# Two-layer graph network with typed messages, edge attention, GRU updates and normalisation

A Trainium2 kernel in raw Bass, and a series of changes to it. Each change is traced through the code, then its result is given.

The kernel sorts 212500 edges by window of 128 nodes and walks them in 110 passes of 16 visits, four slots of four visits each. Within a phase SP loads records, Pool gathers or scatters rows by indirect DMA, VectorE or Pool builds one-hot selection matrices, PE multiplies into eight PSUM banks, and ScalarE copies most of the results out and evaluates Tanh and Exp. The phases follow one another: a per-type table, layer 0 sums and its GRU update, row building and placement, attention with a running maximum, and the layer 1 update. All ordering is by hand: `after` and `after2` turn slot and pass into a semaphore count with a chosen number of slots of slack, while `Chain` counts an engine's own instructions so that it can wait for them.

## The inputs

The reference program's inputs, by name, type and shape:

~~~text
x: float32 [12500, 64]
src: int32 [212500]
dst: int32 [212500]
edge_attr_16: float32 [212500, 16]
edge_type_8: int32 [212500]
L0_gnn_edge_matrix: float32 [8, 4096]
L0_gnn_w_ih: float32 [192, 64]
L0_gnn_w_hh: float32 [192, 64]
L0_gnn_b_ih: float32 [192]
L0_gnn_b_hh: float32 [192]
L1_gnn_W_att1: float32 [144, 144]
L1_gnn_b_att1: float32 [144]
L1_gnn_W_att2: float32 [1, 144]
L1_gnn_b_att2: float32 [1]
L1_gnn_W_lin: float32 [64, 64]
L1_gnn_b_lin: float32 [64]
L1_gnn_W_ih: float32 [192, 64]
L1_gnn_b_ih: float32 [192]
L1_gnn_W_hh: float32 [192, 64]
L1_gnn_b_hh: float32 [192]
~~~

## The kernel

This version passes the check below. Parts that the changes do not touch are left out, as marked.

~~~python
import concourse.bass as bass
from concourse import mybir
from contextlib import ExitStack
P = 128
N_NODES = 12500
N_EDGES = 212500
HID = 64
ATTR = 16
TYPES = 8
GATES = 3 * HID
H1 = 2 * HID + ATTR
BANK = 512
N_WIN = -(-N_NODES // P)
NW = 4 * -(-N_WIN // 4)
N_KEYS = NW
LAST_NODES = N_NODES - (N_WIN - 1) * P
COLS = 1664
SLOTS = P * COLS
TILES = SLOTS // P
LAST_COLS = N_EDGES - (P - 1) * COLS
N_PAD = SLOTS - N_EDGES
PAD_KEY = N_WIN * P
GV = 4
NS = 4
BODY = GV * NS
VISITS = BODY * -(-(-(-N_EDGES // P) + N_WIN - 1) // BODY)
LOOPS = VISITS // BODY
VCHUNK = VISITS // 4
HW = N_WIN - 1
ROW = 84
ROW_ONE = ATTR + HID
ROW_SRC = ROW_ONE + 1
REC = 4
BIG = float(1 << 20)
MASKED = 1.0e30
EPS = 1.0e-5
COUNT_LOOPS = N_KEYS // 2
PLACE_LOOPS = N_KEYS // 2
G_LOOPS = NW // 4
class Chain:
    def __init__(self, eng, sem):
        self.eng, self.sem = eng, sem
        self.base = self.k = self.i = self.per = 0
    def body(self, i, per):
        if not self.per:
            self.base += self.k
        self.i, self.per, self.k = i, per, 0
    def end_body(self):
        assert self.k == self.per, (self.k, self.per)
        self.k = 0
    def end_loop(self, n):
        self.base += n * self.per
        self.i = self.per = self.k = 0
    def do(self, ins):
        self.k += 1
        ins.then_inc(self.sem, 1)
        return self.base + self.i * self.per + self.k
    def need(self, mark):
        self.eng.wait_ge(self.sem, mark)
    def link(self, ins):
        self.need(self.do(ins))
def first(i):
    return isinstance(i, int) and i == 0
def build(nc, x, src, dst, attr, etype, edge_matrix, w_ih0, w_hh0, b_ih0, b_hh0,
          w_att1, b_att1, w_att2, b_att2, w_lin, b_lin, w_ih1, b_ih1, w_hh1, b_hh1, out):
    f32, i32, bf16, u16 = mybir.dt.float32, mybir.dt.int32, mybir.dt.bfloat16, mybir.dt.uint16
    ALU = mybir.AluOpType
    ACT = mybir.ActivationFunctionType
    AX = mybir.AxisListType
    ENG = mybir.EngineType
    ds = bass.ds
    ctx = ExitStack()
    def sb(name, shape, dt=f32):
        return ctx.enter_context(nc.sbuf_tensor(name, shape, dt))
    def sem(name):
        return ctx.enter_context(nc.semaphore(name))
    def sems(name, n):
        return [sem(f"{name}{j}") for j in range(n)]
    def dram(name, shape):
        return nc.dram_tensor(name, shape, f32, kind="Internal").ap()
    def regs(engine, tab, v, top):
        _, r = nc.values_load_multi_w_load_instructions(
            tab[0:1, ds(v, GV)], engines=(engine,), min_val=0, max_val=top,
            skip_runtime_bounds_check_because="the table's entries are bounded when it is made")
        return r
    def per_group(t, a):
        return t.unsqueeze(2).to_broadcast([P, GV, a])
    with ctx:
# ... lines 89 to 100 left out
        RING = 9700
# ... lines 102 to 110 left out
        AT = sb("AT", [HID, TYPES * HID])
# ... lines 112 to 127 left out
        def part(t, n, limit):
            at[0] += n
            assert at[0] <= limit, at[0]
            return t[:, at[0] - n:at[0]]
# ... lines 132 to 147 left out
        def groups(t, n, k):
            return part(t, n * GV * k, RING).rearrange("p (s u k) -> p s u k", s=n, u=GV)
        def marks(n=NS):
            return part(ring, n * GV, RING).rearrange("p (s u) -> p s u", s=n)
        t_h1 = ring[:, t0 + 2 * P + 2 * BANK:t0 + 3 * P + 2 * BANK].rearrange("p (s n) -> p s n", s=2)
        at[0] = 0
        A_D = groups(ring, NS, P)
# ... lines 155 to 158 left out
        B_D = groups(ring, NS, P)
        B_DT = groups(ring, NS, P)
# ... lines 161 to 168 left out
        C_S = groups(ring, NS, P)
        C_MK = groups(ring, NS, P)
        C_ST = groups(ring, NS, P)
        C_V = groups(ring, NS, ROW)
        C_VT = part(ring, GV * P, RING)[0:ATTR + HID, :].rearrange("p (u n) -> p u n", u=GV)
        C_W = groups(ring, 2, HID + 1)
# ... lines 175 to 177 left out
        G_T = part(ring, 8 * P, RING)[0:HID + 1, :].rearrange("p (s u n) -> p s u n", s=2, u=4)
        G_mT = part(ring, 4 * P, RING)[0:HID + 1, :].rearrange("p (s u n) -> p s u n", s=2, u=2)
        def pairs(n):
            return part(ring, 4 * n, RING).rearrange("p (s u n) -> p s u n", s=2, u=2)
# ... lines 182 to 188 left out
        bank = [ctx.enter_context(nc.psum_tensor(f"bank{j}", [P, BANK], f32)) for j in range(8)]
        def four(b, k):
            return b[:, 0:4 * k].rearrange("p (u k) -> p u k", u=4)
        def two(b, k):
            return b[:, 0:2 * k].rearrange("p (u k) -> p u k", u=2)
# ... lines 194 to 219 left out
        N_CONST = 7
        def turn(eng, name):
            eng.sem_inc(turns[name], 1)
        jobs = []
# ... lines 224 to 231 left out
        WR = ATTR + HID
        raw = [ring[0:m, WR * j:WR * j + c] for j, (_, m, c, _) in enumerate(jobs)]
        N_WDMA = len(jobs) + len(biases) + 2
# ... lines 235 to 238 left out
        def tile_of(t, r):
            return t[ds(r, 1), :, :].rearrange("a p k -> (a p) k")
        def run_ticks(eng, tick, ch=None, steps=None):
            def body(i, slots, alive):
                for s in slots:
                    tick(i, s, {k: ((s - k) % NS, i if s >= k else i - 1) for k in range(4) if alive(s, k)})
            def straight(i, slots, alive):
                body(i, slots, alive)
                if ch:
                    ch.base, ch.k = ch.base + ch.k, 0
# ... lines 249 to 253 left out
            with eng.Fori(2, LOOPS) as i:
                if ch:
                    ch.body(i, per)
                body(i, range(NS), lambda s, k: True)
                if ch:
                    ch.end_body()
            if ch:
                ch.end_loop(LOOPS)
            straight(LOOPS, range(3), lambda s, k: s < k)
        def loop(eng, n, body, start=0):
            if start == 0:
                body(0)
                start = 1
            with eng.Fori(start, n) as i:
                body(i)
        def after(eng, s, t, j, back=0, slots=NS, incs=1):
            v = j * slots + (t + 1 - back)
            if not (isinstance(v, int) and v < 1):
                eng.wait_ge(s, v * incs)
        def after2(eng, s, t, j, back=0, incs=1):
            after(eng, s, t, j, back, 2, incs)
        @block.sync
        def _(sp):
# ... lines 277 to 286 left out
            for b, t in biases:
                sp.dma_start(t[HID:HID + 1, :], b.rearrange("(a n) -> a n", a=1)).then_inc(s_w, 16)
            sp.dma_start(w2bc[:, :], w_att2[0:1, :].to_broadcast([P, H1])).then_inc(s_w, 16)
            sp.dma_start(b2bc[:, :], b_att2.rearrange("(a n) -> a n", a=1).to_broadcast([P, 1])).then_inc(s_w, 16)
            sp.dma_start(attr_d[0:N_EDGES, :].rearrange("(a b) k -> a (b k)", a=500),
# ... lines 292 to 298 left out
            def store_table(i):
                for s in range(2):
                    after2(sp, t_cp, s, i)
                    sp.dma_start(tile_of(table_w, i * 2 + s), t_out[:, s, :]).then_inc(t_st[s], 16)
            loop(sp, NW // 2, store_table)
            sp.wait_ge(s_recA, 16)
            sp.wait_ge(s_vtab, 1)
            def load_recA(i):
                for s in range(NS):
                    r = regs(ENG.SP, wtile, i * BODY + s * GV, TILES - 1)
                    after(sp, a_mm, s, i, NS)
                    for u in range(GV):
                        sp.dma_start(A_rec[:, s, u, :], tile_of(recA_t, r[u])).then_inc(a_rec[s], 16)
            loop(sp, LOOPS, load_recA)
            sp.wait_ge(s_kB, 1)
            sp.dma_start(recB.rearrange("(p c) k -> p (c k)", p=P), kB_flat).then_inc(s_recB, 16)
# ... lines 315 to 320 left out
            def load_recB(i):
                for s in range(NS):
                    r = regs(ENG.SP, wtile, i * BODY + s * GV, TILES - 1)
                    if not first(i):
                        sp.wait_ge(b_sc[s], 16 * GV * i)
                    for u in range(GV):
                        sp.dma_start(B_rec[:, s, u, :], tile_of(recB_t, r[u])).then_inc(b_in[s], 16)
                        sp.dma_start(B_row[:, s, u, 0:ATTR], tile_of(attr_t, r[u])).then_inc(b_in[s], 16)
            loop(sp, LOOPS, load_recB)
            sp.wait_ge(b_sent, 1)
            sp.wait_ge(b_padout, 32)
            sp.wait_ge(s_vtab, 2)
            def load_rows(i):
                for s in range(NS):
                    r = regs(ENG.SP, wtile, i * BODY + s * GV, TILES - 1)
                    after(sp, c_W, s, i, NS)
                    for u in range(GV):
                        sp.dma_start(C_V[:, s, u, :], tile_of(rows_t, r[u])).then_inc(c_in[s], 16)
            loop(sp, LOOPS, load_rows)
            sp.wait_ge(n_x, 2 * G_LOOPS)
            sp.dma_start(out[0:whole, :].rearrange("(w p) f -> p w f", p=P), xs[:, 0:N_WIN - 1, :]).then_inc(s_final, 16)
# ... lines 342 to 344 left out
        def _(pool):
# ... lines 346 to 355 left out
                            pattern=[[-1, P]], channel_multiplier=1).then_inc(s_const, 1)
            pool.wait_ge(s_const, 2)
            g.affine_select(out=tri[:, :], in_=ones[:, :], compare_op=ALU.is_gt, fill=0.0, base=0,
                            pattern=[[1, P]], channel_multiplier=-1).then_inc(s_const, 1)
            pool.wait_ge(s_wcopied, len(jobs))
            g.iota(iota_v, pattern=[[1, VISITS]], base=0, channel_multiplier=0,
                   allow_small_or_imprecise_dtypes=True).then_inc(s_iotav, 1)
            pool.wait_ge(s_h, 1)
            def copy_h(i):
                for s in range(2):
                    after2(pool, t_T, s, i, 2)
                    turn(pool, "pool")
                    g.tensor_copy(t_h1[:, s, :], h[:, ds(i * 2 + s, 1), :].rearrange("p a k -> p (a k)")).then_inc(t_h, 1)
            loop(pool, NW // 2, copy_h)
            for s in range(2):
                pool.wait_ge(t_st[s], 16 * (NW // 2))
            pool.wait_ge(s_vtab, 1)
            def gather(i):
                for s in range(NS):
                    after(pool, a_mm, s, i, NS)
                    pool.wait_ge(a_rec[s], 16 * GV * (i + 1))
                    turn(pool, "pool")
                    for u in range(GV):
                        g.indirect_dma_start(
                            out=A_g[:, s, u, :], out_offset=None, in_=table[:, :],
                            in_offset=bass.IndirectOffsetOnAxis(ap=A_rec[:, s, u, 1:2].bitcast(i32), axis=0)).then_inc(a_g[s], 16)
            loop(pool, LOOPS, gather)
            pool.wait_ge(a_done, 1)
            pool.wait_ge(g_ones, 1)
            def copy_in(i):
                for s in range(2):
                    w = ds(i * 4 + s * 2, 2)
                    after2(pool, g_T, s, i, 2)
                    turn(pool, "pool")
                    g.tensor_copy(G_in[:, s, 0:2, :], acc[:, w, 0:HID]).then_inc(g_in, 1)
                    g.tensor_copy(G_in[:, s, 2:4, :], h[:, w, :]).then_inc(g_in, 1)
            loop(pool, G_LOOPS, copy_in)
            pool.wait_ge(b_padout, 32)
            def send(i):
                for s in range(NS):
                    pool.wait_ge(b_in[s], 32 * GV * (i + 1))
                    after(pool, b_row, s, i)
                    after(pool, b_pos, s, i, incs=2)
                    turn(pool, "pool")
                    for u in range(GV):
                        g.indirect_dma_start(
                            out=rows_d[:, :], out_offset=bass.IndirectOffsetOnAxis(ap=B_pos[:, s, u:u + 1], axis=0),
                            in_=B_row[:, s, u, :], in_offset=None, bounds_check=SLOTS - 1, oob_is_err=False).then_inc(b_sc[s], 16)
            loop(pool, LOOPS, send)
            for s in range(NS):
                pool.wait_ge(b_sc[s], 16 * GV * LOOPS)
            g.iota(iota_v, pattern=[[1, VISITS]], base=0, channel_multiplier=0,
                   allow_small_or_imprecise_dtypes=True).then_inc(s_iotav, 1)
            pool.sem_inc(b_sent, 1)
            pool.wait_ge(s_vtab, 2)
            pool.wait_ge(c_init, 1)
            def tick(i, s, stages):
                if 0 in stages:
                    after(pool, c_kl, s, i)
                    after(pool, c_ag, s, i, NS)
                    turn(pool, "pool")
                    for u in range(GV):
                        m = g.tensor_scalar(C_S[:, s, u, :], iota[:, :], C_kl[:, s, u:u + 1], None, ALU.is_equal)
                        if u < GV - 1:
                            ch.do(m)
                    m.then_inc(c_S, 1)
                    after(pool, c_MKt, s, i, NS)
                    after(pool, c_S, s, i)
                    turn(pool, "pool")
                    g.tensor_scalar(C_MK[:, s, :, :], C_S[:, s, :, :], -1.0, MASKED, ALU.add, ALU.mult).then_inc(c_nb, 1)
                if 3 in stages:
# ... lines 427 to 431 left out
                if 2 in stages:
# ... lines 433 to 437 left out
                    for u in range(GV):
                        turn(pool, "pool")
                        ch.link(g.tensor_copy(C_mo[:, t, u:u + 1], mrun[:, ds(r[u], 1)]))
                        turn(pool, "pool")
                        ch.link(g.tensor_scalar(C_mn[:, t, u:u + 1], C_mo[:, t, u:u + 1], C_tm[:, t, u:u + 1], None, ALU.max))
                        turn(pool, "pool")
                        m = g.tensor_copy(mrun[:, ds(r[u], 1)], C_mn[:, t, u:u + 1])
                        if u < GV - 1:
                            ch.link(m)
# ... lines 447 to 451 left out
            def copy_h1(i):
                for s in range(2):
                    after2(pool, n_T, s, i, 2)
                    turn(pool, "pool")
                    g.tensor_copy(G_in[:, s, 2:4, :], h[:, ds(i * 4 + s * 2, 2), :]).then_inc(n_in, 1)
            loop(pool, G_LOOPS, copy_h1)
        @block.scalar
        def _(act):
            a = nc.scalar
            act.wait_ge(s_wT, len(jobs))
            for j, (_, m, c, wT) in enumerate(jobs):
                a.copy(wT, bank[j // 4][0:c, (j % 4) * P:(j % 4) * P + m]).then_inc(s_wcopied, 1)
            act.wait_ge(s_const, N_CONST)
            act.wait_ge(s_var, 1)
            a.activation(small[:, NW:2 * NW], small[:, 0:NW], ACT.Sqrt, bias=eps_t[:, :]).then_inc(s_std, 1)
            def table_copies(i):
                for s in range(2):
                    after2(act, t_T, s, i)
                    after2(act, t_mm, s, i, 2)
                    a.copy(t_hT[:, s, :], bank[s][0:HID, 0:P]).then_inc(t_Tc, 1)
                    after2(act, t_mm, s, i)
                    if not first(i):
                        act.wait_ge(t_st[s], 16 * i)
                    a.copy(t_out[:, s, :], bank[2 + s][:, :]).then_inc(t_cp, 1)
            loop(act, NW // 2, table_copies)
            act.wait_ge(g_ones, 1)
            def update0(i):
                for s in range(2):
                    after2(act, g_T, s, i)
                    after2(act, g_mm, s, i, 2)
                    a.copy(G_T[0:HID, s, :, :], four(bank[s], P)[0:HID]).then_inc(g_Tc, 1)
                    after2(act, g_mm, s, i)
                    after2(act, g_x, s, i, 2)
                    a.activation(G_t[:, s, :, :], two(bank[2 + s], 4 * HID)[:, :, 0:2 * HID], ACT.Tanh, scale=0.5).then_inc(g_t, 1)
                    after2(act, g_v, s, i)
                    a.activation(G_n[:, s, :, :], G_v[:, s, :, :], ACT.Tanh).then_inc(g_n, 1)
            loop(act, G_LOOPS, update0)
            act.wait_ge(s_var, 2)
            a.activation(small[:, NW:2 * NW], small[:, 0:NW], ACT.Sqrt, bias=eps_t[:, :]).then_inc(s_std, 1)
            act.wait_ge(s_recB, 16)
            act.wait_ge(b_pad, 5)
            def rows(i, with_table):
                if with_table:
                    act.wait_ge(b_pT, i + 1)
                    if not first(i):
                        act.wait_ge(b_pmm, i)
                    a.copy(B_hT[0:HID, :], bank[4][0:HID, 2 * P:3 * P]).then_inc(b_pTc, 1)
                for s in range(NS):
                    after(act, b_DT, s, i)
                    after(act, b_hr, s, i, NS)
                    a.copy(B_DT[:, s, :, :], four(bank[s], P)).then_inc(b_DTc, 1)
                    after(act, b_hr, s, i)
                    if not first(i):
                        act.wait_ge(b_sc[s], 16 * GV * i)
                    a.copy(B_row[:, s, :, ATTR:ATTR + HID], four(bank[4 + s], HID)).then_inc(b_row, 1)
                    if with_table and s == 0:
                        act.wait_ge(b_pmm, i + 1)
                        a.copy(p_tab[:, ds(i, 1), :], bank[5][:, 2 * P:2 * P + H1].unsqueeze(1)).then_inc(b_pcp, 1)
            loop(act, NW, lambda i: rows(i, True))
            with act.Fori(NW, LOOPS) as i:
                rows(i, False)
            act.wait_ge(s_vtab, 2)
            def tick(i, s, stages):
                if 0 in stages:
                    after(act, c_St, s, i)
                    after(act, c_mg, s, i, NS)
                    a.copy(C_ST[:, s, :, :], four(bank[0], P)).then_inc(c_STc, 1)
                if 3 in stages:
                    t, j = stages[3]
                    after(act, c_d, t, j)
                    after(act, c_W, t, j, NS)
                    a.activation(C_p[:, t, :], C_d[:, t, :], ACT.Exp).then_inc(c_p, 1)
                if 0 in stages:
                    after(act, c_Vt, s, i)
                    after(act, c_pre, s, i, 1)
                    a.copy(C_VT, four(bank[1], P)[0:ATTR + HID]).then_inc(c_VTc, 1)
                if 2 in stages:
                    t, j = stages[2]
# ... lines 530 to 534 left out
            def update1(i):
                for s in range(2):
                    after2(act, n_T, s, i)
                    after2(act, n_mm, s, i, 2)
                    a.copy(G_T[0:HID + 1, s, 0:2, :], four(bank[s], P)[0:HID + 1, 0:2]).then_inc(n_Tc, 1)
                    a.copy(G_T[0:HID, s, 2:4, :], four(bank[s], P)[0:HID, 2:4]).then_inc(n_Tc, 1)
                    after2(act, n_ms, s, i)
                    after2(act, n_x, s, i, 2)
                    a.copy(G_m[:, s, :, :], two(bank[4 + s], HID)).then_inc(n_msc, 1)
                    a.copy(G_mT[0:HID, s, :, :], two(bank[4 + s][:, 2 * P:4 * P], P)[0:HID]).then_inc(n_msc, 1)
                    after2(act, n_mm, s, i)
                    a.activation(G_t[:, s, :, :], two(bank[2 + s], 4 * HID)[:, :, 0:2 * HID], ACT.Tanh, scale=0.5).then_inc(n_t, 1)
# ... lines 547 to 550 left out
        def _(pe):
# ... lines 552 to 559 left out
            def make_table(i):
                for s in range(2):
                    after2(pe, t_Tc, s, i, 2)
                    after2(pe, t_h, s, i)
                    turn(pe, "pe")
                    tr(bank[s][0:HID, 0:P], t_h1[:, s, :], ident[:, :]).then_inc(t_T, 1)
                for s in range(2):
                    after2(pe, t_Tc, s, i)
                    after2(pe, t_cp, s, i, 2)
                    mm(bank[2 + s][:, :], t_hT[:, s, :], AT[:, :], start=True, stop=True).then_inc(t_mm, 1)
            loop(pe, NW // 2, make_table)
            def visit_counts(k):
                pe.wait_ge(s_cnt, k + 1)
                mm(bank[4][:, 0:N_KEYS], ones[:, :], cnt[:, :], start=True, stop=True)
                mm(bank[4][:, P:P + N_KEYS], tri[:, :], cnt[:, :], start=True, stop=True)
                mm(bank[4][0:N_KEYS, 2 * P:2 * P + 1], cnt[:, :], ones[:, 0:1], start=True, stop=True).then_inc(s_tot, 1)
            def visit_tables(k):
                K = N_KEYS
                pe.wait_ge(s_cc, k + 1)
                mm(bank[5][0:K, 0:1], tri[0:K, 0:K], cc[k][0:K, :], start=True, stop=True).then_inc(s_start, 1)
                pe.wait_ge(s_nt, k + 1)
                mm(bank[5][0:K, 1:2], tri[0:K, 0:K], nt[0:K, :], start=True, stop=True).then_inc(s_vstart, 1)
                pe.wait_ge(s_off, k + 1)
                mm(bank[5][0:HW, 2:3], ident[0:N_WIN, 1:N_WIN], off[0:N_WIN, :], start=True, stop=True).then_inc(s_shift, 1)
                pe.wait_ge(s_vmask, k + 1)
                for q in range(4):
                    m = vmask[0:HW, q * VCHUNK:(q + 1) * VCHUNK]
                    mm(bank[q][:, 0:VCHUNK], ones[0:HW, :], m, start=True, stop=True)
                    last = mm(bank[4 + q][:, 0:VCHUNK], dbc[0:HW, :], m, start=True, stop=True)
                last.then_inc(s_vsum, 1)
            pe.wait_ge(t_cp, NW)
            visit_counts(0)
            visit_tables(0)
            pe.wait_ge(s_vtab, 1)
            pe.wait_ge(a_zero, 1)
            def sums0(i):
                for s in range(NS):
                    after(pe, a_D, s, i)
                    if not first(i):
                        pe.wait_ge(a_acc, BODY * (i - 1) + GV * (s + 1))
                    pe.wait_ge(a_g[s], 16 * GV * (i + 1))
                    for u in range(GV):
                        last = mm(bank[s][:, u * HID:(u + 1) * HID], A_D[:, s, u, :], A_g[:, s, u, :], start=True, stop=True)
                    last.then_inc(a_mm, 1)
            loop(pe, COUNT_LOOPS, sums0)
            visit_counts(1)
            with pe.Fori(COUNT_LOOPS, LOOPS) as i:
                sums0(i)
            pe.wait_ge(a_done, 1)
            pe.wait_ge(g_ones, 1)
            def update0(i):
                for s in range(2):
                    after2(pe, g_Tc, s, i, 2)
                    after2(pe, g_in, s, i, incs=2)
                    turn(pe, "pe")
                    for u in range(4):
                        last = tr(bank[s][0:HID, u * P:(u + 1) * P], G_in[:, s, u, :], ident[:, :])
                    last.then_inc(g_T, 1)
                for s in range(2):
                    after2(pe, g_Tc, s, i)
                    after2(pe, g_x, s, i, 2)
                    for u in range(2):
                        b = bank[2 + s][:, u * 4 * HID:(u + 1) * 4 * HID]
                        mm(b[:, 0:GATES], G_T[:, s, u, :], wih0T[:, :], start=True, stop=False)
                        mm(b[:, 0:2 * HID], G_T[:, s, 2 + u, :], whh0T[:, 0:2 * HID], start=False, stop=False)
                        last = mm(b[:, GATES:4 * HID], G_T[:, s, 2 + u, :], whh0T[:, 2 * HID:GATES], start=False, stop=True)
                    last.then_inc(g_mm, 1)
            loop(pe, G_LOOPS, update0)
            pe.wait_ge(s_h, 2)
            pe.wait_ge(b_pad, 5)
            def rows(i, with_table):
                if with_table:
                    after(pe, b_row, 0, i, NS)
                    pe.wait_ge(b_hc, i + 1)
                    turn(pe, "pe")
                    tr(bank[4][0:HID, 2 * P:3 * P], B_h, ident[:, :]).then_inc(b_pT, 1)
                for s in range(NS):
                    r = regs(ENG.PE, wwin, i * BODY + s * GV, N_WIN - 1)
                    after(pe, b_D, s, i)
                    after(pe, b_DTc, s, i, NS)
                    for u in range(GV):
                        last = tr(bank[s][:, u * P:(u + 1) * P], B_D[:, s, u, :], ident[:, :])
                    last.then_inc(b_DT, 1)
                    after(pe, b_DTc, s, i)
                    after(pe, b_row, s, i, NS)
                    if with_table and s < 2:
                        pe.wait_ge((b_pTc, b_pcp)[s], i + 1)
                    for u in range(GV):
                        last = mm(bank[4 + s][:, u * HID:(u + 1) * HID], B_DT[:, s, u, :],
                                  h[:, ds(r[u], 1), :].rearrange("p a k -> p (a k)"), start=True, stop=True)
                    last.then_inc(b_hr, 1)
                    if with_table and s == 0:
                        after(pe, b_row, 1, i, NS)
                        mm(bank[5][:, 2 * P:2 * P + H1], B_hT[:, :], waT[:, :], start=True, stop=True).then_inc(b_pmm, 1)
            loop(pe, NW, lambda i: rows(i, True))
            with pe.Fori(NW, LOOPS) as i:
                rows(i, False)
            pe.wait_ge(b_row, NS * LOOPS)
            pe.wait_ge(b_pcp, NW)
            visit_tables(1)
            pe.wait_ge(s_vtab, 2)
            def tick(i, s, stages):
                if 3 in stages:
                    t, j = stages[3]
                    after(pe, c_mn, t, j)
                    after(pe, c_d, t, j, 1)
                    for u in range(GV):
                        last = mm(bank[5][:, u:u + 1], C_ST[:, t, u, :], C_mn[:, t, u:u + 1], start=True, stop=True)
                    last.then_inc(c_mg, 1)
                if 0 in stages:
                    after(pe, c_S, s, i)
# ... lines 671 to 679 left out
                if 1 in stages:
# ... lines 681 to 685 left out
                    for u in range(GV):
                        b = bank[2 + u // 2][:, (u % 2) * H1:(u % 2 + 1) * H1]
                        mm(b, C_ST[:, t, u, :], p_tab[:, ds(r[u], 1), :].rearrange("p a k -> p (a k)"), start=True, stop=False)
                        last = mm(b, C_VT[:, u, :], wv[:, :], start=False, stop=True)
                    last.then_inc(c_pre, 1)
# ... lines 691 to 706 left out
            pe.wait_ge(n_ones, 1)
            def update1(i):
                for s in range(2):
                    after2(pe, n_c, s, i)
                    after2(pe, n_Tc, s, i, 2, incs=2)
                    after2(pe, n_in, s, i)
                    turn(pe, "pe")
                    for u in range(2):
                        tr(bank[s][0:HID + 1, u * P:(u + 1) * P], G_c[:, s, u, :], ident[:, :])
                        last = tr(bank[s][0:HID, (2 + u) * P:(3 + u) * P], G_in[:, s, 2 + u, :], ident[:, :])
                    last.then_inc(n_T, 1)
                for s in range(2):
                    after2(pe, n_Tc, s, i, incs=2)
                    after2(pe, n_msc, s, i, 2, incs=2)
                    for u in range(2):
                        mm(bank[4 + s][:, u * HID:(u + 1) * HID], G_T[:, s, u, :], wlinT[:, :], start=True, stop=True)
                        last = mm(bank[4 + s][0:HID, (2 + u) * P:(3 + u) * P], wlinT[:, :], G_T[:, s, u, :], start=True, stop=True)
                    last.then_inc(n_ms, 1)
                    after2(pe, n_msc, s, i, incs=2)
                    after2(pe, n_x, s, i, 2)
                    for u in range(2):
                        b = bank[2 + s][:, u * 4 * HID:(u + 1) * 4 * HID]
                        mm(b[:, 0:GATES], G_T[:, s, 2 + u, :], wih1T[:, :], start=True, stop=False)
                        mm(b[:, 0:2 * HID], G_mT[:, s, u, :], whh1T[:, 0:2 * HID], start=False, stop=False)
                        last = mm(b[:, GATES:4 * HID], G_mT[:, s, u, :], whh1T[:, 2 * HID:GATES], start=False, stop=True)
                    last.then_inc(n_mm, 1)
            loop(pe, G_LOOPS, update1)
        @block.vector
        def _(dve):
            v = nc.vector
            ch = Chain(dve, own["dve"])
            lo = P - 32
            for t, val in ((dst_i, PAD_KEY), (src_i, PAD_KEY), (typ_i, 0)):
                v.memset(t[lo:P, LAST_COLS:COLS], val).then_inc(s_padded, 1)
            v.memset(xs[:, N_WIN - 1:NW, :], 0.0).then_inc(s_padded, 1)
            dve.wait_ge(s_ids, 96)
            dve.wait_ge(s_padded, 4)
# ... lines 744 to 747 left out
            def normalise(k):
# ... lines 749 to 751 left out
                def bc(t):
                    return t.unsqueeze(2).to_broadcast([P, NW, HID])
                ch.link(v.tensor_reduce(mean, xs[:, :, :], AX.X, ALU.add))
                ch.link(v.tensor_scalar(mean, mean, 1.0 / HID, None, ALU.mult))
# ... lines 756 to 765 left out
            def count(w):
                ch.link(v.tensor_scalar(mask, win, iota[:, ds(w, 1)], None, ALU.is_equal, ALU.add, accum_out=cnt[:, ds(w, 1)]))
            dve.wait_ge(s_const, N_CONST)
            with dve.Fori(0, N_KEYS // 2) as i:
                ch.body(i, 2)
                count(i * 2)
                count(i * 2 + 1)
                ch.end_body()
            ch.end_loop(N_KEYS // 2)
            dve.sem_inc(s_cnt, 1)
            K = N_KEYS
            def totals(k):
                dve.wait_ge(s_tot, k + 1)
                v.tensor_copy(cc[k][0:K, :], bank[4][0:K, 2 * P:2 * P + 1]).then_inc(s_cc, 1)
                if k == 1:
                    tot, incl = small[:, 3 * P:3 * P + K], small[:, 2 * P:2 * P + K]
                    ch.link(v.tensor_copy(tot, bank[4][:, 0:K]))
                    ch.link(v.tensor_tensor_scan(incl, tot, tot, 0.0, ALU.add, ALU.max))
                    ch.link(v.tensor_tensor(incl, incl, tot, ALU.subtract))
                    ch.link(v.tensor_tensor(place0[:, :], incl, bank[4][:, P:P + K], ALU.add))
            def visit_table(k):
# ... lines 787 to 810 left out
                for q in range(4):
                    c = slice(q * VCHUNK, (q + 1) * VCHUNK)
                    ch.do(v.tensor_scalar(wbase[:, c], bank[q][:, 0:VCHUNK], float(P), None, ALU.mult))
                    ch.do(v.tensor_copy(wwin[0:1, c], bank[q][0:1, 0:VCHUNK]))
                    ch.link(v.tensor_tensor(iota_v[0:1, c], iota_v[0:1, c], bank[4 + q][0:1, 0:VCHUNK], ALU.add))
                    ch.link(v.tensor_scalar(wtile[0:1, c], iota_v[0:1, c], float(TILES - 1), None, ALU.min))
# ... lines 817 to 829 left out
            def place(w):
                ch.link(v.tensor_scalar(mask, win, iota[:, ds(w, 1)], None, ALU.is_equal))
                ch.link(v.tensor_tensor_scan(scan, mask, mask, place0[:, ds(w, 1)], ALU.add, ALU.max))
                turn(dve, "dve")
                ch.link(v.copy_predicated(kB[:, :, 2], mask.bitcast(u16), scan))
            def sums0(i, extra, steps):
                ch.body(i, NS + steps)
                for s in range(NS):
                    r = regs(ENG.DVE, wwin, i * BODY + s * GV, N_WIN - 1)
                    dve.wait_ge(a_rec[s], 16 * GV * (i + 1))
                    after(dve, a_mm, s, i, NS)
                    ch.link(v.tensor_tensor(A_kl[:, s, :], A_rec[:, s, :, 0], wbase[:, ds(i * BODY + s * GV, GV)], ALU.subtract))
                    v.tensor_tensor(A_D[:, s, :, :], iota[:, :].unsqueeze(1).to_broadcast([P, GV, P]),
                                    per_group(A_kl[:, s, :], P), ALU.is_equal).then_inc(a_D, 1)
# ... lines 844 to 868 left out
            v.tensor_scalar(kB[:, :, 2], kB[:, :, 2], -1.0, None, ALU.add).then_inc(s_kB, 1)
            dve.wait_ge(a_acc, LOOPS * BODY)
            dve.sem_inc(a_done, 1)
            v.memset(G_T[HID:HID + 1, :, :, :], 1.0).then_inc(g_ones, 1)
            def gru(i, s, sT, sV, sN, hid):
                b = two(bank[2 + s], 4 * HID)
                after2(dve, sT, s, i)
                ch.link(v.scalar_tensor_tensor(G_u[:, s, :, :], G_t[:, s, :, 0:HID], 1.0, b[:, :, GATES:4 * HID], ALU.add, ALU.mult))
                v.scalar_tensor_tensor(G_v[:, s, :, :], G_u[:, s, :, :], 0.5, b[:, :, 2 * HID:GATES], ALU.mult, ALU.add).then_inc(sV, 1)
                after2(dve, sN, s, i)
                ch.link(v.tensor_tensor(G_d[:, s, :, :], hid, G_n[:, s, :, :], ALU.subtract))
                ch.link(v.scalar_tensor_tensor(G_e[:, s, :, :], G_t[:, s, :, HID:2 * HID], 1.0, G_d[:, s, :, :], ALU.add, ALU.mult))
                ch.link(v.scalar_tensor_tensor(G_d[:, s, :, :], G_e[:, s, :, :], 0.5, G_n[:, s, :, :], ALU.mult, ALU.add))
            def update0(i):
                ch.body(i, 8)
                for s in range(2):
                    w = ds(i * 4 + s * 2, 2)
                    gru(i, s, g_t, g_v, g_n, h[:, w, :])
                    v.tensor_tensor(xs[:, w, :], xs[:, w, :], G_d[:, s, :, :], ALU.add).then_inc(g_x, 1)
                ch.end_body()
# ... lines 889 to 898 left out
            v.memset(padrows[:, :, ROW_SRC], float(PAD_KEY)).then_inc(b_pad, 1)
            def rows(i, with_table=False):
                ch.body(i, 3 * NS)
                if with_table:
                    if not first(i):
                        dve.wait_ge(b_pT, i)
                    v.tensor_copy(B_h, h[:, ds(i, 1), :].rearrange("p a k -> p (a k)")).then_inc(b_hc, 1)
                for s in range(NS):
                    dve.wait_ge(b_in[s], 32 * GV * (i + 1))
                    v.tensor_tensor(B_kl[:, s, :], B_rec[:, s, :, 0], wbase[:, ds(i * BODY + s * GV, GV)], ALU.subtract).then_inc(b_kl, 1)
                    after(dve, b_kl, s, i)
                    after(dve, b_DT, s, i, NS)
                    v.tensor_tensor(B_D[:, s, :, :], iota[:, :].unsqueeze(1).to_broadcast([P, GV, P]),
                                    per_group(B_kl[:, s, :], P), ALU.is_equal).then_inc(b_D, 1)
                    ch.link(v.tensor_scalar(B_ge[:, s, :], B_kl[:, s, :], 0.0, None, ALU.is_ge))
                    ch.link(v.scalar_tensor_tensor(B_in[:, s, :], B_kl[:, s, :], float(P), B_ge[:, s, :], ALU.is_lt, ALU.mult))
                    ch.link(v.scalar_tensor_tensor(B_sh[:, s, :], B_rec[:, s, :, 2], -BIG, B_in[:, s, :], ALU.add, ALU.mult))
                    if not first(i):
                        dve.wait_ge(b_sc[s], 16 * GV * i)
                    v.tensor_copy(B_row[:, s, :, ROW_SRC], B_rec[:, s, :, 1]).then_inc(b_pos, 1)
                    v.tensor_scalar(B_pos[:, s, :], B_sh[:, s, :], BIG, None, ALU.add).then_inc(b_pos, 1)
                ch.end_body()
# ... lines 921 to 929 left out
            def tick(i, s, stages):
                if 0 in stages:
                    dve.wait_ge(c_in[s], 16 * GV * (i + 1))
                    after(dve, c_S, s, i, NS)
                    v.tensor_tensor(C_kl[:, s, :], C_V[:, s, :, ROW_SRC], wbase[:, ds(i * BODY + s * GV, GV)], ALU.subtract).then_inc(c_kl, 1)
                if 3 in stages:
                    t, j = stages[3]
# ... lines 937 to 975 left out
            run_ticks(dve, tick, ch, {3: 1 + GV - 1, 1: 2 * (GV - 1) + 1})
            dve.wait_ge(c_acc, NS * LOOPS)
            v.memset(G_T[HID:HID + 1, :, 2:4, :], 1.0).then_inc(n_ones, 1)
            ch.link(v.memset(G_mT[HID:HID + 1, :, :, :], 1.0))
# ... lines 980 to 1000 left out
_INS = ['x', 'src', 'dst', 'edge_attr_16', 'edge_type_8', 'L0_gnn_edge_matrix', 'L0_gnn_w_ih', 'L0_gnn_w_hh',
        'L0_gnn_b_ih', 'L0_gnn_b_hh', 'L1_gnn_W_att1', 'L1_gnn_b_att1', 'L1_gnn_W_att2', 'L1_gnn_b_att2',
        'L1_gnn_W_lin', 'L1_gnn_b_lin', 'L1_gnn_W_ih', 'L1_gnn_b_ih', 'L1_gnn_W_hh', 'L1_gnn_b_hh']
_OUTS = [((12500, 64), 'float32')]
def kernel(**inputs):
# ... lines 1006 to 1011 left out
    for name in _INS:
        a = _np.ascontiguousarray(inputs[name])
        arrays[f"in_{name}_dram"] = a
        args.append(nc.dram_tensor(f"in_{name}_dram", a.shape, _mybir.dt.from_np(a.dtype), kind="ExternalInput").ap())
    for i, (shape, dtype) in enumerate(_OUTS):
        dt = _mybir.dt.from_np(_np.dtype(dtype))
        args.append(nc.dram_tensor(f"out_{i}_dram", shape, dt, kind="ExternalOutput").ap())
# ... lines 1019 to 1022 left out
~~~

## The check

Each version is built for the chip and then run in the instruction-level simulator with its race detector on. The run must end, and the outputs must be finite and agree with the reference within bounds. A version can fail by a data race (a PSUM bank conflict among them), a semaphore race, a deadlock, NaN or inf, wrong values, a read of memory that it has not written, or a refusal by the build. The simulator fills memory that was never written with NaN and refuses most reads of bytes that still belong to an earlier tile.

## Change 1, to the kernel above

~~~diff
--- before.py
+++ after.py
@@ -504,9 +504,9 @@
                     if not first(i):
                         act.wait_ge(b_sc[s], 16 * GV * i)
                     a.copy(B_row[:, s, :, ATTR:ATTR + HID], four(bank[4 + s], HID)).then_inc(b_row, 1)
-                    if with_table and s == 0:
-                        act.wait_ge(b_pmm, i + 1)
-                        a.copy(p_tab[:, ds(i, 1), :], bank[5][:, 2 * P:2 * P + H1].unsqueeze(1)).then_inc(b_pcp, 1)
+                if with_table:
+                    act.wait_ge(b_pmm, i + 1)
+                    a.copy(p_tab[:, ds(i, 1), :], bank[5][:, 2 * P:2 * P + H1].unsqueeze(1)).then_inc(b_pcp, 1)
             loop(act, NW, lambda i: rows(i, True))
             with act.Fori(NW, LOOPS) as i:
                 rows(i, False)
@@ -587,7 +587,6 @@
                     mm(bank[q][:, 0:VCHUNK], ones[0:HW, :], m, start=True, stop=True)
                     last = mm(bank[4 + q][:, 0:VCHUNK], dbc[0:HW, :], m, start=True, stop=True)
                 last.then_inc(s_vsum, 1)
-            pe.wait_ge(t_cp, NW)
             visit_counts(0)
             visit_tables(0)
             pe.wait_ge(s_vtab, 1)
@@ -629,7 +628,8 @@
             pe.wait_ge(b_pad, 5)
             def rows(i, with_table):
                 if with_table:
-                    after(pe, b_row, 0, i, NS)
+                    if not first(i):
+                        pe.wait_ge(b_pTc, i)
                     pe.wait_ge(b_hc, i + 1)
                     turn(pe, "pe")
                     tr(bank[4][0:HID, 2 * P:3 * P], B_h, ident[:, :]).then_inc(b_pT, 1)
@@ -642,14 +642,14 @@
                     last.then_inc(b_DT, 1)
                     after(pe, b_DTc, s, i)
                     after(pe, b_row, s, i, NS)
-                    if with_table and s < 2:
-                        pe.wait_ge((b_pTc, b_pcp)[s], i + 1)
                     for u in range(GV):
                         last = mm(bank[4 + s][:, u * HID:(u + 1) * HID], B_DT[:, s, u, :],
                                   h[:, ds(r[u], 1), :].rearrange("p a k -> p (a k)"), start=True, stop=True)
                     last.then_inc(b_hr, 1)
-                    if with_table and s == 0:
-                        after(pe, b_row, 1, i, NS)
+                    if with_table and s == 1:
+                        pe.wait_ge(b_pTc, i + 1)
+                        if not first(i):
+                            pe.wait_ge(b_pcp, i)
                         mm(bank[5][:, 2 * P:2 * P + H1], B_hT[:, :], waT[:, :], start=True, stop=True).then_inc(b_pmm, 1)
             loop(pe, NW, lambda i: rows(i, True))
             with pe.Fori(NW, LOOPS) as i:
@@ -722,6 +722,7 @@
                         mm(bank[4 + s][:, u * HID:(u + 1) * HID], G_T[:, s, u, :], wlinT[:, :], start=True, stop=True)
                         last = mm(bank[4 + s][0:HID, (2 + u) * P:(3 + u) * P], wlinT[:, :], G_T[:, s, u, :], start=True, stop=True)
                     last.then_inc(n_ms, 1)
+                for s in range(2):
                     after2(pe, n_msc, s, i, incs=2)
                     after2(pe, n_x, s, i, 2)
                     for u in range(2):
~~~

The change defers the `p_tab` copy past the slot loop, moves the table matmul to slot 1 under other waits, drops PE's `t_cp` wait, and splits the second loop of PE's `update1`. Two things are to be checked: whether PE's writes to `bank[2]`, `bank[3]` and `bank[5]` stay ordered against ScalarE's reads, and whether PE's and ScalarE's waits in `update1` can all be met in their new order.

In the last pass of `table_copies` (`i` = 49, `s` = 1) ScalarE reads `bank[3]` into `t_out`, and that copy raises `t_cp` to 100. PE's last `make_table` matmul waits for `t_cp` ≥ 98 and `t_Tc` ≥ 100; the `t_hT` copy that raises the latter stands behind the last `bank[2]` read but in front of the `bank[3]` read. With `pe.wait_ge(t_cp, NW)` gone, `visit_tables(0)` waits on `s_cc`, `s_nt`, `s_off` and `s_vmask` and writes 440 columns of `bank[3]`. Counts 98 and 100 do not cover the read, so both engines use one bank unordered. The Trainium skill's page "PSUM — Partial Sum Buffer" says the hardware does not arbitrate this.

Two more faults follow later. In `rows`, slot 1's `b_hr` lets ScalarE read `bank[5]` while PE's table matmul writes it. In `update1`, PE's second loop needs `n_Tc` ≥ 4 at `s` = 1 of pass 0; ScalarE has raised 2 and waits for `n_mm` ≥ 1, raised only in PE's third loop: a deadlock. `visit_tables(0)` precedes both, so the `bank[3]` race is met first.

Verdict: it fails with a data race.

Result: the version failed with a data race.

~~~text
PsumBankConflict: PSUM bank conflict (core 0): PE WRITE(bank3) and the earlier Activation READ(bank3) both use PSUM bank 3, partitions 0-31, and nothing orders them: the earlier instruction is Activation instruction #218 and engine PE is only synchronized with Activation instructions through #217. Two engines may not access one 2048-byte PSUM bank within the same 32-partition quadrant at the same time, reads included and whether or not their bytes overlap (here partitions 0-127 on Activation and 0-127 on PE): the bank is one single-ported RAM per partition and the hardware does not arbitrate. On trn2 the NEFF runs to completion and NRT reports TRAINIUM_NC_ERROR_TYPE_PSUM_COLLISION (NRT_EXEC_COMPLETED_WITH_ERR, code 1004), a colliding read can return corrupted data and a colliding Activation or DVE write is mostly dropped; measured for every pairing of a PE write, an Activation read or write and a DVE read or write in one block, clean across quadrants and across banks. Order the two with a semaphore wait, or put them on different banks. (neuron-cc's scheduler fences such pairs, in a pass concourse does not run; Tile serializes the accesses to each PSUM bank.)
[cut]
~~~

## Change 2, to the kernel above

~~~diff
--- before.py
+++ after.py
@@ -642,8 +642,6 @@
                     last.then_inc(b_DT, 1)
                     after(pe, b_DTc, s, i)
                     after(pe, b_row, s, i, NS)
-                    if with_table and s < 2:
-                        pe.wait_ge((b_pTc, b_pcp)[s], i + 1)
                     for u in range(GV):
                         last = mm(bank[4 + s][:, u * HID:(u + 1) * HID], B_DT[:, s, u, :],
                                   h[:, ds(r[u], 1), :].rearrange("p a k -> p (a k)"), start=True, stop=True)
~~~

The change removes PE's waits on `b_pTc` and `b_pcp` before the matmuls of slots 0 and 1 in `rows`. Two things are to be checked: whether the copy into `B_hT` is complete before the table matmul reads it, and whether the `p_tab` copy has finished reading `bank[5]` before the slot 1 matmuls write that bank.

On ScalarE, pass i of `rows` begins with the copy into `B_hT`, which reads `bank[4]`. Slot 0's copy into `B_DT` stands behind it and raises `b_DTc` to 4i + 1. PE keeps `after(pe, b_DTc, s, i)`, which at slot 0 asks for 4i + 1, in front of the matmuls into `bank[4]` and of the table matmul that reads `B_hT`. By the Trainium skill's page "PSUM — Partial Sum Buffer" ScalarE's queue is a strict FIFO, so that count also covers the `B_hT` copy.

The `p_tab` copy closes ScalarE's slot 0 after `act.wait_ge(b_pmm, i + 1)` and reads columns 256 to 399 of `bank[5]`. Slot 1's copy into `B_DT` is next and raises `b_DTc` to 4i + 2. PE's slot 1 asks for exactly 4i + 2 before it writes columns 0 to 255 of `bank[5]`, so the read lies before the write. PE raises `b_pmm` at the end of its slot 0, ahead of that wait, and no circle forms.

Verdict: it passes the check.

Result: the version passed the check.

## Change 3, to the kernel above

~~~diff
--- before.py
+++ after.py
@@ -629,7 +629,8 @@
             pe.wait_ge(b_pad, 5)
             def rows(i, with_table):
                 if with_table:
-                    after(pe, b_row, 0, i, NS)
+                    if not first(i):
+                        pe.wait_ge(b_pTc, i)
                     pe.wait_ge(b_hc, i + 1)
                     turn(pe, "pe")
                     tr(bank[4][0:HID, 2 * P:3 * P], B_h, ident[:, :]).then_inc(b_pT, 1)
~~~

The change makes PE's transpose of `B_h` in `rows` wait for the previous pass's `b_pTc` instead of the previous pass's slot 0 `b_row`. Two things are to be checked: whether ScalarE's slot 0 copy into `B_row` has finished reading `bank[4]` before the transpose writes that bank, and whether the count `i` on `b_pTc` stands for the copy that frees the transpose's columns.

ScalarE's slot 0 copy into `B_row` reads columns 0 to 255 of `bank[4]`; the transpose writes columns 256 to 383 on 64 partitions of the same bank, so the two need an order. Before the transpose of pass i, PE has been through slot 3 of pass i − 1, where `after(pe, b_DTc, s, i)` asked for 4i. ScalarE raises that count with slot 3's copy into `B_DT`, behind the slot 0 `B_row` copy of the same pass. The Trainium skill's page "PSUM — Partial Sum Buffer" gives ScalarE a strict FIFO, so the read is over. In pass 0 the removed call computed 1 − 4 = −3 and also waited for nothing.

`b_pTc` rises once per pass, with the copy of columns 256 to 383 into `B_hT`. Passes 0 to i − 1 give i. The copy of pass i first needs `b_pT` ≥ i + 1, which this transpose raises, so count i stands for the copy of pass i − 1. PE already asked for that same count in slot 0 of pass i − 1, so the new wait can be met.

Verdict: it passes the check.

Result: the version passed the check.

## Change 4, to the kernel above

~~~diff
--- before.py
+++ after.py
@@ -371,22 +371,24 @@
                 pool.wait_ge(t_st[s], 16 * (NW // 2))
             pool.wait_ge(s_vtab, 1)
             def gather(i):
+                ch.body(i, NS)
                 for s in range(NS):
                     after(pool, a_mm, s, i, NS)
                     pool.wait_ge(a_rec[s], 16 * GV * (i + 1))
-                    turn(pool, "pool")
+                    ch.do(pool.nop())
                     for u in range(GV):
                         g.indirect_dma_start(
                             out=A_g[:, s, u, :], out_offset=None, in_=table[:, :],
                             in_offset=bass.IndirectOffsetOnAxis(ap=A_rec[:, s, u, 1:2].bitcast(i32), axis=0)).then_inc(a_g[s], 16)
+                ch.end_body()
             loop(pool, LOOPS, gather)
+            ch.end_loop(LOOPS)
             pool.wait_ge(a_done, 1)
             pool.wait_ge(g_ones, 1)
             def copy_in(i):
                 for s in range(2):
                     w = ds(i * 4 + s * 2, 2)
                     after2(pool, g_T, s, i, 2)
-                    turn(pool, "pool")
                     g.tensor_copy(G_in[:, s, 0:2, :], acc[:, w, 0:HID]).then_inc(g_in, 1)
                     g.tensor_copy(G_in[:, s, 2:4, :], h[:, w, :]).then_inc(g_in, 1)
             loop(pool, G_LOOPS, copy_in)
~~~

The change replaces `turn` in `gather` with a nop counted on Pool's chain `ch`, and removes `turn` from `copy_in`. Two things are to be checked: whether the marks that `ch` computes after `gather` equal the increments its semaphore has received, and whether the copies into `G_in` still follow the `a_done`, `g_ones` and `g_T` waits without the `turn`.

`loop` calls `gather` with 0 and then traces it once inside a `Fori` from 1 to 110. Each body issues `ch.do(pool.nop())` four times, so `end_body` finds k = 4 = `per`. The semaphore receives 4 + 109·4 = 440 increments. Inside the `Fori`, `ch.body` sees `per` = 4 and leaves `base` alone; `ch.end_loop(LOOPS)` adds 110·4 = 440 and clears `i`, `per` and `k`. Later marks therefore start from the true count. The marks that the nops return are dropped, so no wait takes a nop for the completion of a gather, and the `a_mm` and `a_rec` waits still stand in front of the DMAs.

`turn` is `eng.sem_inc(turns[name], 1)`, an increment that holds Pool for nothing, and no printed line waits on `turns`. In `copy_in` the waits on `a_done` and `g_ones` still precede the loop. `after2(pool, g_T, s, i, 2)` still asks for 2i + s − 1, the count raised by the last transpose of the same `G_in` slot one pass earlier. Both copies follow it and raise `g_in` twice, as PE's `incs=2` expects.

Verdict: it passes the check.

Result: the version passed the check.

## Change 5, on top of change 4

~~~diff
--- before.py
+++ after.py
@@ -371,39 +371,40 @@
                 pool.wait_ge(t_st[s], 16 * (NW // 2))
             pool.wait_ge(s_vtab, 1)
             def gather(i):
-                ch.body(i, NS)
                 for s in range(NS):
                     after(pool, a_mm, s, i, NS)
                     pool.wait_ge(a_rec[s], 16 * GV * (i + 1))
-                    ch.do(pool.nop())
+                    turn(pool, "pool")
                     for u in range(GV):
                         g.indirect_dma_start(
                             out=A_g[:, s, u, :], out_offset=None, in_=table[:, :],
                             in_offset=bass.IndirectOffsetOnAxis(ap=A_rec[:, s, u, 1:2].bitcast(i32), axis=0)).then_inc(a_g[s], 16)
-                ch.end_body()
             loop(pool, LOOPS, gather)
-            ch.end_loop(LOOPS)
             pool.wait_ge(a_done, 1)
             pool.wait_ge(g_ones, 1)
             def copy_in(i):
                 for s in range(2):
                     w = ds(i * 4 + s * 2, 2)
                     after2(pool, g_T, s, i, 2)
+                    turn(pool, "pool")
                     g.tensor_copy(G_in[:, s, 0:2, :], acc[:, w, 0:HID]).then_inc(g_in, 1)
                     g.tensor_copy(G_in[:, s, 2:4, :], h[:, w, :]).then_inc(g_in, 1)
             loop(pool, G_LOOPS, copy_in)
             pool.wait_ge(b_padout, 32)
             def send(i):
+                ch.body(i, NS)
                 for s in range(NS):
                     pool.wait_ge(b_in[s], 32 * GV * (i + 1))
                     after(pool, b_row, s, i)
                     after(pool, b_pos, s, i, incs=2)
-                    turn(pool, "pool")
+                    ch.do(pool.nop())
                     for u in range(GV):
                         g.indirect_dma_start(
                             out=rows_d[:, :], out_offset=bass.IndirectOffsetOnAxis(ap=B_pos[:, s, u:u + 1], axis=0),
                             in_=B_row[:, s, u, :], in_offset=None, bounds_check=SLOTS - 1, oob_is_err=False).then_inc(b_sc[s], 16)
+                ch.end_body()
             loop(pool, LOOPS, send)
+            ch.end_loop(LOOPS)
             for s in range(NS):
                 pool.wait_ge(b_sc[s], 16 * GV * LOOPS)
             g.iota(iota_v, pattern=[[1, VISITS]], base=0, channel_multiplier=0,
~~~

The change restores `turn` in `gather` and `copy_in`, and in `send` replaces it with a nop counted on Pool's chain `ch`. Two things are to be checked: whether `ch`'s base after `send` matches its semaphore's count when `tick` waits on later marks, and whether the scatters still start only after the `b_in`, `b_row` and `b_pos` waits that cover `B_row` and `B_pos`.

Each `send` body holds four `ch.do(pool.nop())`, and `ch.body(i, NS)` declares four, so the assertion in `end_body` holds. Body 0 runs once and the `Fori` 109 times, which gives 440 increments. `ch.end_loop(LOOPS)` adds 110·4 = 440 to `base` and clears `per`, `i` and `k`. In `gather` the four counted nops and the 440 added to `base` leave together, so nothing remains on either side. A mark in `tick` is thus reached only when the increments before it have arrived.

For slot s of pass i, `b_in[s]` must reach 128(i + 1): SP issues eight loads of 16 per slot and pass, among them columns 0 to 15 of `B_row`. ScalarE fills columns 16 to 79 and raises `b_row` to 4i + s + 1. VectorE writes column `ROW_SRC` and `B_pos`, raising `b_pos` twice per slot, and Pool asks for 2(4i + s + 1). All three waits stand before the nop, and the scatters after it. The nop replaces an increment that held nothing back, so the scatters start from finished `B_row` and `B_pos`.

Verdict: it passes the check.

Result: the version passed the check.
